# A change to a kernel

A Trainium2 kernel in raw Bass. Each change is traced through the code before it is run; then its result is given, and at the end why.

## The inputs

The reference program's inputs, by name, type and shape:

~~~text
x: float32 [16, 100, 256]
ctx_1024: float32 [16, 361, 256]
_lenS2: int32 [16]
L0_attn_qkv_w: float32 [256, 768]
L0_attn_qkv_b: float32 [768]
L0_attn_out_w: float32 [256, 256]
L0_attn_out_b: float32 [256]
L0_xattn_WQ: float32 [16, 256, 64]
L0_xattn_bQ: float32 [16, 64]
L0_xattn_WK: float32 [16, 256, 64]
L0_xattn_bK: float32 [16, 64]
L0_xattn_WV: float32 [16, 256, 64]
L0_xattn_bV: float32 [16, 64]
L0_xattn_WO: float32 [1024, 256]
L0_xattn_bO: float32 [256]
L0_ffn_router_w: float32 [256, 14]
L0_ffn_w1: float32 [14, 256, 512]
L0_ffn_b1: float32 [14, 512]
L0_ffn_w2: float32 [14, 512, 256]
L0_ffn_b2: float32 [14, 256]
~~~

## The kernel

This version passes the check below. Parts that the changes do not touch are left out, as marked.

~~~python
from contextlib import ExitStack
import numpy as np
import concourse.bass as bass
from concourse import mybir
F32 = mybir.dt.float32
F32R = mybir.dt.float32r
BF16 = mybir.dt.bfloat16
I32 = mybir.dt.int32
ALU = mybir.AluOpType
ACT = mybir.ActivationFunctionType
AX_X = mybir.AxisListType.X
B, T, D = 16, 100, 256
TK = 361
H = 16
HD = D // H
DK = 64
DC = H * DK
NE, F = 14, 512
P = 128
KC = D // P
GB = 4
NG = B // GB
GT = GB * T
UH = 4
UW = UH * T
UB = H // UH
NU = GB * UB
PAIRS = DC // P
EB = 6
MORE = (B * T - 1) // P
ET = -(-(NE + MORE) // EB)
SLOTS = 3
NEG = -1.0e6
EPS = 1e-5
OUT_OF_RANGE = 4096
class Signal:
    def __init__(self, sem, names):
        self.sem = sem
        self.place = {n: k + 1 for k, n in enumerate(names)}
        self.count = len(names)
    def value(self, turn, name):
        return turn * self.count + self.place[name]
    def at(self, turn, name):
        return self.sem, self.value(turn, name)
    def end(self, turn):
        return self.sem, turn * self.count + self.count
    def mark(self, instruction, name):
        assert name in self.place, name
        instruction.then_inc(self.sem, 1)
# ... lines 50 to 52 left out
        for own, kinds in (("self", OWN), ("rest", [k for k in PROJECTIONS if k not in OWN])):
# ... lines 54 to 59 left out
    def at(self, turn, step):
        return self.of_step[step].at(turn, step)
    def mark(self, instruction, step):
        self.of_step[step].mark(instruction, step)
    def ends(self, it, first):
        out = []
        for signal in dict.fromkeys(self.of_step.values()):
            ahead = [s for s in first if s in signal.place]
            out.append(signal.at(it + 1, ahead[-1]) if ahead else signal.end(it))
        return out
FIRST = [("xT", 0), ("qk", 0), ("rotary", 0), ("v", 0), ("qkT", 0), ("xT", 1)]
def self_placement():
    extra = {t: [] for t in range(NU + 10)}
    for j in range(1, GB):
        extra[UB * j - 4] += [("qk", j), ("rotary", j)]
        extra[UB * j - 2] += [("qkT", j)]
        extra[UB * j - 1] += [("v", j)] + ([("xT", j + 1)] if j + 1 < GB else [])
    for j, t in enumerate((4, 5, 8, 9)):
        extra[t] += [("cT", j)]
    for m, t in enumerate((9, 10, 13, 14, 17, 18, 21, 21)):
        extra[t] += [("K", m)]
    for t, half in ((16, (0, 0)), (17, (0, 1)), (19, (1, 0)), (21, (1, 1))):
        extra[t] += [("V",) + half]
    for j in range(GB):
        extra[UB * j + 8] = [("out", j)] + extra[UB * j + 8]
        extra[UB * j + 9] = [("norm1", j)] + extra[UB * j + 9]
        extra[UB * j + 10] = [("yT", j)] + extra[UB * j + 10]
    return extra
def cross_placement():
    extra = {t: [] for t in range(NU + 10)}
    for m in range(4, PAIRS):
        extra[m // 2 - 2] += [("Q", m)]
    for j in range(2, GB):
        extra[UB * j - 1] += [("V", j, 0)]
        extra[UB * j] += [("V", j, 1)]
    for j in range(GB):
        extra[UB * j + 8] += [("wo", j)]
        extra[UB * j + 9] += [("norm2", j)]
        extra[UB * j + 10] += [("rT", j)]
        extra[UB * j + 11] += [("logits", j)]
    extra[NU + 1] += FIRST[:1]
    extra[NU + 2] += FIRST[1:3]
    extra[NU + 5] = FIRST[3:5] + extra[NU + 5]
    extra[NU + 6] += FIRST[5:6]
    return extra
def attention_plan():
    def phase(unit0, extra):
        steps = []
        for t in range(NU + 10):
            if t < NU:
                steps.append(("scores", unit0 + t))
            if 0 <= t - 1 < NU:
                steps.append(("sums", unit0 + t - 1))
            steps += extra[t]
            if 0 <= t - 3 < NU:
                steps.append(("pv", unit0 + t - 3))
            if 0 <= t - 2 < NU:
                steps.append(("turn", unit0 + t - 2))
            if 0 <= t - 3 < NU and (t - 3) % 2:
                steps.append(("pv_out", (unit0 + t - 3) // 2))
        return steps
    return phase(0, self_placement()) + [("Q", m) for m in range(4)] + phase(NU, cross_placement()), FIRST
PROJECTIONS = ("xT", "qk", "v", "qkT", "cT", "K", "out", "yT", "V", "Q", "wo", "rT", "logits")
OWN = ("xT", "qk", "v", "qkT")
SPLIT = ("xT", "cT", "yT")
def post_ln_decoder(nc, x, ctx, lens, qkv_w, qkv_b, out_w, out_b, WQ, bQ, WK, bK, WV, bV, WO, bO,
                    router_w, w1, b1, w2, b2, out):
    freqs = np.power(np.float32(10000.0), np.arange(0, HD, 2, dtype=np.float32) / np.float32(HD)).astype(np.float32)
# ... lines 128 to 132 left out
    def const(name, a):
        return nc.inline_tensor(np.ascontiguousarray(a, np.float32), name=name).ap()
    c_ident = const("c_ident", np.eye(P))
    c_rotary = const("c_rotary", rotary_table)
    c_later = const("c_later", later)
    c_iota = const("c_iota", np.tile(np.arange(P), (P, 1)))
    c_own = const("c_own", own_head)
    c_before = const("c_before", np.triu(np.ones((T, T)), 1))
    c_experts_before = const("c_experts_before", np.tile(np.triu(np.ones((NE, NE)), 1).T.reshape(1, -1), (P, 1)))
    c_token = const("c_token", np.tile(np.arange(T)[:, None], (1, 1)))
    c_batch = const("c_batch", np.tile(np.arange(B)[None, :], (T, 1)))
    c_filled = const("c_filled", np.tile(P * (1 + np.arange(MORE))[None, :], (P, 1)))
    ctx_use = nc.dram_tensor("ctx_use", [B, T, D], F32, kind="Internal").ap()
    rows = nc.dram_tensor("token_rows", [B * T, D], F32, kind="Internal").ap()
    plan, first = attention_plan()
    bank_of = {s: k % 2 for k, s in enumerate([s for s in plan if s[0] in PROJECTIONS])}
    bank_order = [[s for s in bank_of if bank_of[s] == p] for p in range(2)]
    top = ExitStack()
    with top:
        def sem(name):
            return top.enter_context(nc.semaphore(name))
        def psum(name, dt=F32):
            return top.enter_context(nc.psum_tensor(name, [P, 512], dt))
        def sb(name, shape, dt=F32, stack=top):
            return stack.enter_context(nc.sbuf_tensor(name, shape, dt))
        bank = [psum(f"bank{k}") for k in range(8)]
        ident = sb("ident", [P, P])
        iota = sb("iota", [P, P])
        half_power = sb("half_power", [P, 1])
        logits_all = sb("logits_all", [T, B, NE])
        before = sb("before", [T, T])
        att = ExitStack()
        with att:
            def ab(name, shape, dt=F32):
                return sb(name, shape, dt, att)
# ... lines 168 to 211 left out
            added = ab("added", [T, D])
            stats = ab("stats", [T, 6])
            waiter = ab("waiter", [1, 1])
            mean_var = ab("mean_var", [T, 2])
            var_eps = ab("var_eps", [T, 1])
            rstd = ab("rstd", [T, 1])
            fix_a, fix_b = qX[:, 0, 0:D], qX[:, 1, 0:D]
            len_row = ab("len_row", [1, B], I32)
            sc_bank, pt_bank, pv_bank, pj_bank = bank[0:2], bank[2:4], bank[4:6], bank[6:8]
            small_in = sem("small_in")
            lens_in = sem("lens_in")
            raw_in = [sem(f"raw_in{k}") for k in range(2)]
            weights_hi = sem("weights_hi")
            weights_lo = sem("weights_lo")
            set_up = sem("set_up")
            ctx_copied = sem("ctx_copied")
            ctx_fixed = sem("ctx_fixed")
            fix_dma = [sem(f"fix_dma{b}") for b in range(B)]
            fix_step = [sem(f"fix_step{b}") for b in range(B)]
            x_in = sem("x_in")
            c_in = sem("c_in")
# ... lines 233 to 256 left out
            ln_done = Signal(sem("ln_done"), ln_names)
            mask_ready = Signal(sem("mask_ready"), list(range(GB)))
            BEFORE_LOOP = -1
            def turn_of(step, it):
                return it + 1 if step in first else it
            stage = kX[:, :, :, :, :].rearrange("p j m h t -> p (j m h t)")
            block = att.enter_context(nc.Block())
            HALF = GB * PAIRS * 2 * T // 2
            def stage_loads():
                def h(k, n, w):
                    return stage[:, (k % 2) * HALF:(k % 2) * HALF + n * w].rearrange("p (c w) -> p c w", c=n)
                loads = [
                    ([h(0, KC, 3 * D)], [qkv_w.rearrange("(c p) n -> p c n", p=P)]),
                    ([h(1, KC, D)], [out_w.rearrange("(c p) n -> p c n", p=P)]),
                ]
                for k, W in ((2, WK), (3, WV), (4, WQ)):
                    v = h(k, KC, DC)
                    loads.append((
                        [v[:, c, :].rearrange("p (h k) -> p h k", h=H) for c in range(KC)],
                        [W[:, c * P:(c + 1) * P, :].rearrange("h p k -> p h k") for c in range(KC)],
                    ))
                loads.append(([h(5, PAIRS, D)], [WO.rearrange("(m p) n -> p m n", p=P)]))
                return loads
            split_dst = [Wqkv, Wout, WKs, WVs, WQs, WOs]
            split_width = [KC * 3 * D, KC * D, KC * DC, KC * DC, KC * DC, PAIRS * D]
            raw_count = [1, 1, KC, KC, KC, 1]
            stage_pieces = [k + 1 for k in range(6)]
            def raw_value(k):
                return 16 * sum(raw_count[n] for n in range(k % 2, k + 1, 2))
            def flat(t):
                return t[:, :, :].rearrange("p c w -> p (c w)")
            def raw(k):
                return stage[:, (k % 2) * HALF:(k % 2) * HALF + split_width[k]]
            N_SMALL = 13 * 16
            @block.sync
            def _(sp):
                bc = lambda ap, n, w: ap.rearrange("(o n) -> o n", o=1).broadcast_to([n, w])
                sp.dma_start(len_row[:, :], lens.rearrange("(o n) -> o n", o=1)).then_inc(lens_in, 16)
                sp.dma_start(len_i[:, :], bc(lens, T, B)).then_inc(lens_in, 16)
                sp.dma_start(ctx_use, ctx[:, 0:T, :]).then_inc(ctx_copied, 16)
                for dst, src in (
                    (ident[:, :], c_ident), (iota[:, :], c_iota), (rotary[:, :], c_rotary),
                    (later_sb[:, :], c_later), (own[:, :], c_own), (before[:, :], c_before),
                    (qkv_bias[:, :], bc(qkv_b, T, 3 * D)), (out_bias[:, :], bc(out_b, T, D)),
                    (v_bias[:, :], bV.rearrange("(o h) k -> o (h k)", o=1).broadcast_to([T, DC])),
                    (o_bias[:, :], bc(bO, T, D)),
                    (q_bias[:, :], bQ.rearrange("(m two) k -> (two k) m", two=2)),
                    (k_bias[:, :], bK.rearrange("(m two) k -> (two k) m", two=2)),
                    (Wr[:, :, :], router_w.rearrange("(c p) e -> p c e", p=P)),
                ):
                    sp.dma_start(dst, src, allow_slow_non_contiguous=True).then_inc(small_in, 16)
                sp.dma_start(xs[:, :, :], x[0:GB].rearrange("b t d -> t b d")).then_inc(x_in, 16)
                for k, (dst, src) in enumerate(stage_loads()):
                    if k >= 2:
                        sp.wait_ge(weights_lo, stage_pieces[k - 2])
                    for d, s in zip(dst, src):
                        sp.dma_start(d, s).then_inc(raw_in[k % 2], 16)
                sp.wait_ge(ctx_fixed, 1)
                for g in range(NG):
                    if g:
                        sp.wait_ge(*pj_ready.at(g - 1, ("rT", GB - 1)))
                        sp.wait_ge(y_stored, 16 * GB * g)
                    sp.dma_start(cy[:, :, :], ctx_use[GB * g:GB * (g + 1)].rearrange("b t d -> t b d")).then_inc(c_in, 16)
                    sp.wait_ge(*pj_taken.at(g, ("out", GB - 1)))
                    b0 = GB * min(g + 1, NG - 1)
                    sp.dma_start(xs[:, :, :], x[b0:b0 + GB].rearrange("b t d -> t b d")).then_inc(x_in, 16)
                    for j in range(GB):
                        sp.wait_ge(*ln_done.at(g, ("wo", j)))
                        t0 = (g * GB + j) * T
                        sp.dma_start(rows[t0:t0 + T, :], cy[:, j, :]).then_inc(y_stored, 16)
                sp.wait_ge(y_stored, 16 * B)
            @block.gpsimd
            def _(pool):
                pool.memset(half_power[:, :], -0.5).then_inc(set_up, 1)
                pool.memset(vS[:, :, :, :], 0.0).then_inc(set_up, 1)
                pool.memset(kD[:, :, :, :, :], 0.0).then_inc(set_up, 1)
                pool.wait_ge(lens_in, 32)
                pool.wait_ge(ctx_copied, 16)
                for b in range(B):
                    length = pool.value_load(len_row[0:1, b:b + 1])
                    with pool.If(length <= 0):
                        step, dma = fix_step[b], fix_dma[b]
                        pool.memset(fix_b[:, :], 0.0).then_inc(step, 1)
                        pool.wait_ge(step, 1)
                        pool.dma_start(fix_a[:, :], ctx[b, 0:P, :]).then_inc(dma, 16)
                        pool.dma_start(fix_b[0:TK - 2 * P, :], ctx[b, 2 * P:TK, :]).then_inc(dma, 16)
                        pool.wait_ge(dma, 32)
                        pool.tensor_tensor(fix_b[:, :], fix_a[:, :], fix_b[:, :], ALU.add).then_inc(step, 1)
                        pool.wait_ge(step, 2)
                        pool.dma_start(fix_a[:, :], ctx[b, P:2 * P, :]).then_inc(dma, 16)
                        pool.wait_ge(dma, 48)
                        pool.tensor_tensor(fix_b[:, :], fix_a[:, :], fix_b[:, :], ALU.add).then_inc(step, 1)
                        pool.wait_ge(step, 3)
                        pool.partition_all_reduce(fix_a[:, :], fix_b[:, :], P, bass.bass_isa.ReduceOp.add).then_inc(step, 1)
                        pool.wait_ge(step, 4)
                        pool.tensor_scalar(fix_b[:, :], fix_a[:, :], 1.0 / TK, 0.0, ALU.mult, ALU.add).then_inc(step, 1)
                        pool.wait_ge(step, 5)
                        pool.dma_start(ctx_use[b], fix_b[0:T, :]).then_inc(dma, 16)
                        pool.wait_ge(dma, 64)
                pool.memset(fix_a[0:1, 2:3], 0.0).then_inc(ctx_fixed, 1)
                pool.wait_ge(small_in, N_SMALL)
                pool.wait_ge(weights_lo, 6)
                pool.memset(stage[:, :], 0.0).then_inc(set_up, 1)
                def do(step, it):
                    g = turn_of(step, it)
                    kind, n = step[0], step[1]
                    if kind == "rotary":
                        pool.wait_ge(*pj_ready.at(g, ("xT", n)))
                        x_biased.mark(pool.tensor_tensor(xs[:, n, :], xs[:, n, :], out_bias[:, :], ALU.add), n)
                    elif kind == "sums":
                        pool.wait_ge(*inv_ready.at(g, n))
                        s = n % SLOTS
                        v = probs[:, s, :].rearrange("p (h k) -> p h k", h=UH)
                        r = row_inv[:, s, :].unsqueeze(2).broadcast_to([T, UH, T])
                        probs_ready.mark(pool.tensor_tensor(v, v, r, ALU.mult), n)
                    elif kind in ("out", "wo"):
                        pool.wait_ge(*ln_eps.at(g, step))
                        ln_rstd.mark(pool.tensor_tensor(rstd[:, :], var_eps[:, :], half_power[0:T, :], ALU.pow), step)
                    elif kind == "yT":
                            pool.wait_ge(*pj_ready.at(g, ("yT", n)))
                            y1_biased.mark(pool.tensor_tensor(y1[:, n, :], y1[:, n, :], o_bias[:, :], ALU.add), n)
                for step in first:
                    do(step, BEFORE_LOOP)
                with pool.Fori(0, NG) as it:
                    for step in plan:
                        do(step, it)
            @block.scalar
            def _(act):
                for k in range(6):
                    act.wait_ge(raw_in[k % 2], raw_value(k))
                    act.copy(flat(split_dst[k][0]), raw(k)).then_inc(weights_hi, 1)
                act.wait_ge(small_in, N_SMALL)
                act.activation(ident_neg[:, :], ident[0:T, 0:T], ACT.Copy, scale=NEG).then_inc(set_up, 1)
                act.activation(q_bias_scaled[:, :], q_bias[:, :], ACT.Copy, scale=DK ** -0.5).then_inc(set_up, 1)
                act.wait_ge(lens_in, 32)
                act.copy(len_f[:, :], len_i[:, :]).then_inc(set_up, 1)
                act.wait_ge(set_up, 7)
                def do(step, it):
                    g = turn_of(step, it)
                    kind, n = step[0], step[1]
                    if kind in PROJECTIONS:
                        p = bank_of[step]
                        ps = pj_bank[p]
                    if kind in SPLIT:
# ... lines 401 to 446 left out
                    elif kind == "rT":
                        act.wait_ge(*pj_ready.at(g, step))
                        pj_taken.mark(act.copy(rT[:, :, :], ps[:, 0:KC * T].rearrange("p (c t) -> p c t", c=KC)), step)
                for step in first:
                    do(step, BEFORE_LOOP)
                with act.Fori(0, NG) as it:
                    for step in plan:
                        do(step, it)
                    for last in pj_ready.ends(it, first):
                        act.wait_ge(*last)
            @block.vector
            def _(dve):
                for k in range(6):
                    dve.wait_ge(weights_hi, k + 1)
                    dve.wait_ge(raw_in[k % 2], raw_value(k))
                    dve.tensor_tensor(flat(split_dst[k][1]), raw(k), flat(split_dst[k][0]).bitcast(F32), ALU.subtract).then_inc(weights_lo, 1)
                dve.wait_ge(small_in, N_SMALL)
                dve.wait_ge(set_up, 7)
                def moments(step, g, ps, residual):
                    pj_taken.mark(dve.tensor_tensor(added[:, :], ps, residual, ALU.add), step)
                    dve.wait_ge(*pj_taken.at(g, step))
# ... lines 468 to 472 left out
                    ln_eps.mark(dve.tensor_scalar(var_eps[:, :], mean_var[:, 1:2], EPS, None, ALU.add), step)
                def normalise(step, g, dst):
                    dve.wait_ge(*ln_rstd.at(g, step))
                    ln_done.mark(dve.tensor_scalar(dst, added[:, :], mean_var[:, 0:1], rstd[:, :], ALU.subtract, ALU.mult), step)
                def do(step, it):
                    g = turn_of(step, it)
                    kind, n = step[0], step[1]
                    if kind in PROJECTIONS:
                        p = bank_of[step]
                        ps = pj_bank[p]
                    if kind in SPLIT:
# ... lines 484 to 578 left out
                        dve.wait_ge(*pj_ready.at(g, step))
                        i = dve.tensor_copy(logits_all[:, bass.ds(g * GB + n, 1), :].rearrange("p o e -> p (o e)"), ps[0:T, 0:NE])
                        pj_taken.mark(i, step)
                for step in first:
                    do(step, BEFORE_LOOP)
                with dve.Fori(0, NG) as it:
                    for step in plan:
                        do(step, it)
                    for last in pj_ready.ends(it, first):
                        dve.wait_ge(*last)
                    dve.wait_ge(*probs_ready.end(it))
            @block.tensor
            def _(pe):
                pe.wait_ge(small_in, N_SMALL)
                pe.wait_ge(set_up, 7)
                pe.wait_ge(weights_lo, 6)
                def taken(turn, steps, but=None):
                    last = {}
                    for step in sorted(steps, key=lambda s: pj_taken.of_step[s].place[s]):
# ... lines 598 to 609 left out
                def do(step, it):
                    g = turn_of(step, it)
                    kind, n = step[0], step[1]
                    if kind in PROJECTIONS:
                        p = bank_of[step]
                        ps = pj_bank[p]
                        bank_before = [s for s in bank_order[p][:bank_order[p].index(step)] if s in first or it is not BEFORE_LOOP]
                        own_signal = None
                        if bank_before:
                            own_signal = pj_taken.of_step[bank_before[-1]]
                            pe.wait_ge(*own_signal.at(turn_of(bank_before[-1], it), bank_before[-1]))
                        needed = {"qk": [("xT", n)], "v": [("xT", n)], "logits": [("rT", n)],
                                  "K": [("cT", j) for j in range(GB)], "V": [("cT", j) for j in range(GB)],
                                  "Q": [("yT", j) for j in range(GB)]}.get(kind, [])
                        taken(g, needed, but=own_signal)
                    if kind in ("xT", "cT", "yT", "rT"):
                        if kind == "xT":
                            pe.wait_ge(x_in, g * 16 + 16)
                            src = xs[:, n, :]
                        elif kind == "cT":
                            pe.wait_ge(c_in, g * 16 + 16)
                            src = cy[:, n, :]
                        elif kind == "yT":
                            pe.wait_ge(*ln_done.at(g, ("out", n)))
# ... lines 634 to 728 left out
                                col = ((head // 2) % 4) * T
                                i = pe.matmul(ps[r:r + DK, col:col + T], vX[:, j % 2, head * DK:(head + 1) * DK], pt, start=True, stop=True)
                        pv_done.mark(i, n)
                for step in first:
                    do(step, BEFORE_LOOP)
                with pe.Fori(0, NG) as it:
                    for step in plan:
                        do(step, it)
                    for last in pj_taken.ends(it, first):
                        pe.wait_ge(*last)
        experts_block(nc, top, sem, sb, bank, ident, iota, half_power, before, logits_all, rows,
                      c_experts_before, c_token, c_batch, c_filled, w1, b1, w2, b2, out)
def experts_block(nc, top, sem, sb, bank, ident, iota, half_power, before, logits_all, rows,
                  c_experts_before, c_token, c_batch, c_filled, w1, b1, w2, b2, out):
    NX = EB * (ET + 1)
    FT = F // P
    EARLY = 2
# ... lines 746 to 845 left out
    RANKS = slice(0, B * NE)
    block = top.enter_context(nc.Block())
    @block.sync
    def _(sp):
        sp.dma_start(experts_before[:, :, :].rearrange("p a b -> p (a b)"), c_experts_before).then_inc(tables_in, 16)
        sp.dma_start(token_c[:, :], c_token).then_inc(tables_in, 16)
        sp.dma_start(batch_c[:, :], c_batch).then_inc(tables_in, 16)
        sp.dma_start(filled_c[:, :], c_filled).then_inc(tables_in, 16)
        for k in range(EB):
            sp.dma_start(w1s[:, k, :, :], w1[k].rearrange("(c p) f -> p c f", p=P)).then_inc(w1_in[k], 16)
            sp.dma_start(w2s[:, k, :, :], w2[k].rearrange("(c p) d -> p c d", p=P)).then_inc(w2_in[k], 16)
        for e in range(NE):
            sp.dma_start(b1c[:, e, :], b1[e].rearrange("(c p) -> p c", p=P), allow_slow_non_contiguous=True).then_inc(b_in, 16)
        sp.dma_start(b2r[:, :, :], b2.rearrange("(o e) d -> o e d", o=1).broadcast_to([P, NE, D])).then_inc(b_in, 16)
        sp.wait_ge(expert_ready, 2)
        with sp.Fori(1, ET) as g:
            used = sp.value_load(turn_used[0:1, bass.ds(g, 1)])
            with sp.If(used > 0):
                for k in range(EB):
                    e = sp.value_load(expert_i[0:1, bass.ds(g * EB + k, 1)], min_val=0, max_val=NE - 1)
                    sp.wait_ge(*fc1_ready.at(g - 1, k))
                    sp.dma_start(w1s[:, k, :, :], w1[bass.ds(e, 1)].rearrange("o (c p) f -> p (o c) f", p=P)).then_inc(w1_in[k], 16)
                    sp.wait_ge(*fc2_ready.at(g - 1, k))
                    sp.dma_start(w2s[:, k, :, :], w2[bass.ds(e, 1)].rearrange("o (c p) d -> p (o c) d", p=P)).then_inc(w2_in[k], 16)
    @block.tensor
    def _(pe):
        pe.wait_ge(route_set, 2)
        pe.wait_ge(chosen_ready, 1)
        flat = chosen[:, :, :].rearrange("t b e -> t (b e)")
        for b in range(B):
            i = pe.matmul(inv_bank[:, 0:NE], ones_b[:, :], chosen[:, b, :], start=(b == 0), stop=(b == B - 1))
        i.then_inc(ranked, 1)
        pe.matmul(rank_bank[0:T, RANKS], before_b[:, :], flat, start=True, stop=False, skip_group_check=True)
        for b in range(B - 1):
            later = B - 1 - b
            i = pe.matmul(rank_bank[0:T, (b + 1) * NE:B * NE].rearrange("t (b e) -> t b e", b=later), ones_b[:, 0:T],
                          chosen[:, b:b + 1, :].broadcast_to([T, later, NE]), start=False, stop=(b == B - 2), skip_group_check=True)
        i.then_inc(ranked, 1)
        pe.wait_ge(at_ready, 2)
        for b in range(B):
            i = pe.matmul(xT_bank[0][:, 0:6 * NX], at_row[:, b, :], at_blk[:, b, :, :].rearrange("t c n -> t (c n)"),
                          start=(b == 0), stop=(b == B - 1))
        i.then_inc(inverted, 1)
        def turn_x(k, turn, loaded):
            pe.wait_ge(x_loaded[k], loaded)
            for c in range(KC):
                i = pe.transpose(xT_bank[k % 2][:, c * P:(c + 1) * P], xin[k][:, c * P:(c + 1) * P], ident[:, :])
            xT_ready.mark(i, k)
        def fc2(k, g):
            pe.wait_ge(w2_in[k], g * 16 + 16)
            pe.wait_ge(*gelu_ready.at(g, k))
            pe.wait_ge(*y_free.at(g, k))
            for f in range(FT):
                i = pe.matmul(y_bank[k % 2][:, 0:D], hT[:, k, f, :], w2s[:, k, f, :], start=(f == 0), stop=(f == FT - 1))
            fc2_ready.mark(i, k)
        pe.wait_ge(index_ready, 3)
        for k in range(EARLY):
            turn_x(k, 0, 16)
        with pe.Fori(0, ET) as g:
            used = pe.value_load(turn_used[0:1, bass.ds(g, 1)])
            with pe.If(used > 0):
                for k in range(EB):
                    pe.wait_ge(w1_in[k], g * 16 + 16)
                    pe.wait_ge(*xT_taken.at(g, k))
                    for f in range(FT):
                        for c in range(KC):
                            i = pe.matmul(h_bank[k % 2][:, f * P:(f + 1) * P], w1s[:, k, c, f * P:(f + 1) * P], xTs[:, k, c, :],
                                          start=(c == 0), stop=(c == KC - 1))
                    fc1_ready.mark(i, k)
                    n = k + EARLY
                    turn_x(n % EB, g, g * 16 + (16 if n < EB else 32))
                    if k:
                        fc2(k - 1, g)
                fc2(EB - 1, g)
    @block.scalar
    def _(act):
        act.wait_ge(route_set, 1)
        act.copy(before_b[:, :], before[:, :]).then_inc(route_set, 1)
        act.wait_ge(shift_ready, 1)
        act.activation(logit_exp[:, :, :], logit_shift[:, :, :], ACT.Exp).then_inc(logit_exp_ready, 1)
        act.wait_ge(b_in, 16 * (NE + 1))
        act.wait_ge(expert_ready, 2)
        def take_x(k, turn):
            act.wait_ge(*xT_ready.at(turn, k))
            xT_taken.mark(act.copy(xTs[:, k, :, :].rearrange("p c t -> p (c t)"), xT_bank[k % 2][:, 0:D]), k)
        for k in range(EARLY):
            take_x(k, 0)
        with act.Fori(0, ET) as g:
            used = act.value_load(turn_used[0:1, bass.ds(g, 1)])
            with act.If(used > 0):
                for k in range(EB):
                    e = act.value_load(expert_i[0:1, bass.ds(g * EB + k, 1)], min_val=0, max_val=NE - 1)
                    act.wait_ge(*fc1_ready.at(g, k))
                    for f in range(FT):
                        i = act.activation(hT[:, k, f, :], h_bank[k % 2][:, f * P:(f + 1) * P], ACT.Gelu,
                                           bias=b1c[:, bass.ds(e, 1), f:f + 1].rearrange("p o f -> p (o f)"))
                    gelu_ready.mark(i, k)
                    n = k + EARLY
                    take_x(n % EB, g if n < EB else g + 1)
        with act.Fori(0, ET) as g:
            used = act.value_load(turn_used[0:1, bass.ds(g, 1)])
            with act.If(used > 0):
                for k in range(EB):
                    act.wait_ge(out_stored[k], g * 16 + 32)
                act.copy(stored_mark[:, bass.ds(g, 1)], ident[0:1, 0:1])
    @block.gpsimd
    def _(pool):
        pool.memset(ones_b[:, :], 1.0).then_inc(route_set, 1)
        for k in range(EB):
            pool.dma_start(res[k][:, 0:MORE], c_filled).then_inc(out_stored[k], 16)
        pool.wait_ge(gate_ready, 3)
        pool.wait_ge(blocks_marked, 1)
        for c in range(2):
            i = pool.tensor_tensor(at_blk[:, :, 3 + c, :], at_blk[:, :, 0, :],
                                   gate_part[:, c, :].unsqueeze(2).broadcast_to([T, B, NX]), ALU.mult)
        i.then_inc(at_ready, 1)
        def gather(k, blk, copied, count):
            pool.tensor_copy(load_x[k][:, :], load_i[:, bass.ds(blk, 1)]).then_inc(copied, 1)
            pool.wait_ge(index_ready, 3)
            pool.wait_ge(copied, count)
            pool.indirect_dma_start(out=xin[k][:, :], out_offset=None, in_=rows,
                                    in_offset=bass.IndirectOffsetOnAxis(ap=load_x[k][:, :], axis=0)).then_inc(x_loaded[k], 16)
        pool.wait_ge(index_ready, 3)
        for k in range(EB):
            gather(k, k, first_x_ready, k + 1)
        with pool.Fori(0, ET) as g:
            used = pool.value_load(turn_used[0:1, bass.ds(g, 1)])
            with pool.If(used > 0):
                for k in range(EB):
                    pool.wait_ge(*ve_ready.at(g, k))
                    rs_ready.mark(pool.tensor_tensor(rs[:, k % 2, :], ve[:, k % 2, :], half_power[:, :], ALU.pow), k)
                    pool.wait_ge(out_stored[k], g * 16 + 16)
                    store_x_ready.mark(pool.tensor_copy(store_x[k][:, :], store_i[:, bass.ds(g * EB + k, 1)]), k)
                    count = pool.snap(store_x_ready.value(g, k))
                    pool.wait_ge(index_ready, 3)
                    pool.wait_ge(store_x_ready.sem, count)
                    pool.wait_ge(res_ready.sem, count)
                    pool.indirect_dma_start(out=out.rearrange("b t d -> (b t) d"), out_offset=bass.IndirectOffsetOnAxis(ap=store_x[k][:, :], axis=0),
                                            in_=res[k][:, :], in_offset=None, bounds_check=B * T - 1, oob_is_err=False).then_inc(out_stored[k], 16)
                    pool.wait_ge(*y_summed.at(g, k))
                    gather(k, g * EB + (EB + k), load_x_ready.sem, load_x_ready.value(g, k))
# ... lines 987 to 1079 left out
_INS = ["x", "ctx_1024", "_lenS2", "L0_attn_qkv_w", "L0_attn_qkv_b", "L0_attn_out_w", "L0_attn_out_b",
        "L0_xattn_WQ", "L0_xattn_bQ", "L0_xattn_WK", "L0_xattn_bK", "L0_xattn_WV", "L0_xattn_bV",
        "L0_xattn_WO", "L0_xattn_bO", "L0_ffn_router_w", "L0_ffn_w1", "L0_ffn_b1", "L0_ffn_w2", "L0_ffn_b2"]
_OUTS = [((B, T, D), "float32")]
def kernel(**inputs):
# ... lines 1085 to 1090 left out
    for name in _INS:
        a = _np.ascontiguousarray(inputs[name])
        arrays[f"in_{name}_dram"] = a
        args.append(nc.dram_tensor(f"in_{name}_dram", a.shape, _mybir.dt.from_np(a.dtype), kind="ExternalInput").ap())
    for i, (shape, dtype) in enumerate(_OUTS):
        dt = _mybir.dt.from_np(_np.dtype(dtype))
        args.append(nc.dram_tensor(f"out_{i}_dram", shape, dt, kind="ExternalOutput").ap())
# ... lines 1098 to 1102 left out
~~~

## The check

Each version is built for the chip and then run in the instruction-level simulator with its race detector on. The run must end, and the outputs must be finite and agree with the reference within bounds. A version can fail by a data race, a semaphore race, a deadlock, NaN or inf, wrong values, a read of memory that it has not written, or a refusal by the build. The simulator fills memory that was never written with NaN and refuses most reads of bytes that still belong to an earlier tile.

## Change 1, to the kernel above

~~~diff
--- before.py
+++ after.py
@@ -102,7 +102,7 @@
     extra[NU + 5] = FIRST[3:5] + extra[NU + 5]
     extra[NU + 6] += FIRST[5:6]
     return extra
-def attention_plan():
+def attention_plan(splits=()):
     def phase(unit0, extra):
         steps = []
         for t in range(NU + 10):
@@ -118,9 +118,15 @@
             if 0 <= t - 3 < NU and (t - 3) % 2:
                 steps.append(("pv_out", (unit0 + t - 3) // 2))
         return steps
-    return phase(0, self_placement()) + [("Q", m) for m in range(4)] + phase(NU, cross_placement()), FIRST
+    extra = self_placement()
+    for k, t in enumerate(splits):
+        extra[t] = [("split", EARLY_PIECES + k)] + extra[t]
+    return phase(0, extra) + [("Q", m) for m in range(4)] + phase(NU, cross_placement())
 PROJECTIONS = ("xT", "qk", "v", "qkT", "cT", "K", "out", "yT", "V", "Q", "wo", "rT", "logits")
 OWN = ("xT", "qk", "v", "qkT")
+EARLY_PIECES = 3
+SPLIT_STEPS = (3, 4, 6, 7, 9, 10, 12, 13)
+PIECES = {"qk": 2, "v": 2, "out": 3, "K": 5, "V": 7, "Q": 9, "wo": 11}
 SPLIT = ("xT", "cT", "yT")
 def post_ln_decoder(nc, x, ctx, lens, qkv_w, qkv_b, out_w, out_b, WQ, bQ, WK, bK, WV, bV, WO, bO,
                     router_w, w1, b1, w2, b2, out):
@@ -142,9 +148,10 @@
     c_token = const("c_token", np.tile(np.arange(T)[:, None], (1, 1)))
     c_batch = const("c_batch", np.tile(np.arange(B)[None, :], (T, 1)))
     c_filled = const("c_filled", np.tile(P * (1 + np.arange(MORE))[None, :], (P, 1)))
-    ctx_use = nc.dram_tensor("ctx_use", [B, T, D], F32, kind="Internal").ap()
+    ctx_mean = nc.dram_tensor("ctx_mean", [B, T, D], F32, kind="Internal").ap()
     rows = nc.dram_tensor("token_rows", [B * T, D], F32, kind="Internal").ap()
-    plan, first = attention_plan()
+    plan, first = attention_plan(), FIRST
+    first_turn_plan = attention_plan(splits=SPLIT_STEPS)
     bank_of = {s: k % 2 for k, s in enumerate([s for s in plan if s[0] in PROJECTIONS])}
     bank_order = [[s for s in bank_of if bank_of[s] == p] for p in range(2)]
     top = ExitStack()
@@ -215,16 +222,18 @@
             mean_var = ab("mean_var", [T, 2])
             var_eps = ab("var_eps", [T, 1])
             rstd = ab("rstd", [T, 1])
-            fix_a, fix_b = qX[:, 0, 0:D], qX[:, 1, 0:D]
+            keys_flat = kX[:, :, :, :, :].rearrange("p j m h t -> p (j m h t)")
+            fix_a, fix_b = keys_flat[:, 0:D], keys_flat[:, D:2 * D]
             len_row = ab("len_row", [1, B], I32)
             sc_bank, pt_bank, pv_bank, pj_bank = bank[0:2], bank[2:4], bank[4:6], bank[6:8]
             small_in = sem("small_in")
+            late_in = sem("late_in")
             lens_in = sem("lens_in")
-            raw_in = [sem(f"raw_in{k}") for k in range(2)]
+            raw_in = [sem(f"raw_in{k}") for k in range(3)]
             weights_hi = sem("weights_hi")
             weights_lo = sem("weights_lo")
             set_up = sem("set_up")
-            ctx_copied = sem("ctx_copied")
+            late_set = sem("late_set")
             ctx_fixed = sem("ctx_fixed")
             fix_dma = [sem(f"fix_dma{b}") for b in range(B)]
             fix_step = [sem(f"fix_step{b}") for b in range(B)]
@@ -257,66 +266,81 @@
             ln_done = Signal(sem("ln_done"), ln_names)
             mask_ready = Signal(sem("mask_ready"), list(range(GB)))
             BEFORE_LOOP = -1
+            def first_turn(it):
+                return isinstance(it, int)
+            first_of_kind = [("qk", 0), ("v", 0), ("out", 0), ("K", 0), ("V", 0, 0), ("Q", 0), ("wo", 0)]
             def turn_of(step, it):
                 return it + 1 if step in first else it
-            stage = kX[:, :, :, :, :].rearrange("p j m h t -> p (j m h t)")
             block = att.enter_context(nc.Block())
-            HALF = GB * PAIRS * 2 * T // 2
-            def stage_loads():
-                def h(k, n, w):
-                    return stage[:, (k % 2) * HALF:(k % 2) * HALF + n * w].rearrange("p (c w) -> p c w", c=n)
-                loads = [
-                    ([h(0, KC, 3 * D)], [qkv_w.rearrange("(c p) n -> p c n", p=P)]),
-                    ([h(1, KC, D)], [out_w.rearrange("(c p) n -> p c n", p=P)]),
-                ]
-                for k, W in ((2, WK), (3, WV), (4, WQ)):
-                    v = h(k, KC, DC)
-                    loads.append((
-                        [v[:, c, :].rearrange("p (h k) -> p h k", h=H) for c in range(KC)],
-                        [W[:, c * P:(c + 1) * P, :].rearrange("h p k -> p h k") for c in range(KC)],
-                    ))
-                loads.append(([h(5, PAIRS, D)], [WO.rearrange("(m p) n -> p m n", p=P)]))
-                return loads
-            split_dst = [Wqkv, Wout, WKs, WVs, WQs, WOs]
-            split_width = [KC * 3 * D, KC * D, KC * DC, KC * DC, KC * DC, PAIRS * D]
-            raw_count = [1, 1, KC, KC, KC, 1]
-            stage_pieces = [k + 1 for k in range(6)]
-            def raw_value(k):
-                return 16 * sum(raw_count[n] for n in range(k % 2, k + 1, 2))
-            def flat(t):
-                return t[:, :, :].rearrange("p c w -> p (c w)")
+            def pieces():
+                out = []
+                def add(parts, cut, source):
+                    out.append((cut(parts[0]), cut(parts[1]), source))
+                for c in range(KC):
+                    add(Wqkv, lambda t: t[:, c, :], [qkv_w[c * P:(c + 1) * P, :]])
+                add(Wout, lambda t: t[:, :, :].rearrange("p c w -> p (c w)"), [out_w.rearrange("(c p) n -> p c n", p=P)])
+                for parts, W in ((WKs, WK), (WVs, WV), (WQs, WQ)):
+                    for c in range(KC):
+                        add(parts, lambda t: t[:, c, :], [W[:, c * P:(c + 1) * P, :].rearrange("h p k -> p h k")])
+                for c in range(2):
+                    m = slice(c * PAIRS // 2, (c + 1) * PAIRS // 2)
+                    add(WOs, lambda t: t[:, m, :].rearrange("p c w -> p (c w)"), [WO.rearrange("(m p) n -> p m n", p=P)[:, m, :]])
+                return out
+            weight_pieces = pieces()
+            slots = qX[:, :, :].rearrange("p m t -> p (m t)")[:, 0:3 * DC].rearrange("p (s w) -> p s w", s=3)
             def raw(k):
-                return stage[:, (k % 2) * HALF:(k % 2) * HALF + split_width[k]]
-            N_SMALL = 13 * 16
+                return slots[:, k % 3, 0:weight_pieces[k][0].shape[1]]
+            def raw_there(k):
+                return raw_in[k % 3], 16 * (k // 3 + 1)
+            N_SMALL = 5 * 16
+            N_LATE = 8 * 16
             @block.sync
             def _(sp):
+                def load_piece(k):
+                    if k >= 3:
+                        sp.wait_ge(weights_lo, k - 2)
+                    source = weight_pieces[k][2][0]
+                    target = raw(k)
+                    if len(source.shape) == 3:
+                        target = target.rearrange("p (c w) -> p c w", c=source.shape[1])
+                    sp.dma_start(target, source).then_inc(raw_in[k % 3], 16)
                 bc = lambda ap, n, w: ap.rearrange("(o n) -> o n", o=1).broadcast_to([n, w])
                 sp.dma_start(len_row[:, :], lens.rearrange("(o n) -> o n", o=1)).then_inc(lens_in, 16)
                 sp.dma_start(len_i[:, :], bc(lens, T, B)).then_inc(lens_in, 16)
-                sp.dma_start(ctx_use, ctx[:, 0:T, :]).then_inc(ctx_copied, 16)
+                sp.dma_start(ident[:, :], c_ident).then_inc(small_in, 16)
+                sp.dma_start(xs[:, :, :], x[0:GB].rearrange("b t d -> t b d")).then_inc(x_in, 16)
+                for k in range(EARLY_PIECES - 1):
+                    load_piece(k)
                 for dst, src in (
-                    (ident[:, :], c_ident), (iota[:, :], c_iota), (rotary[:, :], c_rotary),
-                    (later_sb[:, :], c_later), (own[:, :], c_own), (before[:, :], c_before),
+                    (rotary[:, :], c_rotary), (own[:, :], c_own),
                     (qkv_bias[:, :], bc(qkv_b, T, 3 * D)), (out_bias[:, :], bc(out_b, T, D)),
+                ):
+                    sp.dma_start(dst, src).then_inc(small_in, 16)
+                load_piece(EARLY_PIECES - 1)
+                for dst, src in (
+                    (later_sb[:, :], c_later), (iota[:, :], c_iota), (before[:, :], c_before),
                     (v_bias[:, :], bV.rearrange("(o h) k -> o (h k)", o=1).broadcast_to([T, DC])),
                     (o_bias[:, :], bc(bO, T, D)),
+                    (k_bias[:, :], bK.rearrange("(m two) k -> (two k) m", two=2)),
                     (q_bias[:, :], bQ.rearrange("(m two) k -> (two k) m", two=2)),
-                    (k_bias[:, :], bK.rearrange("(m two) k -> (two k) m", two=2)),
                     (Wr[:, :, :], router_w.rearrange("(c p) e -> p c e", p=P)),
                 ):
-                    sp.dma_start(dst, src, allow_slow_non_contiguous=True).then_inc(small_in, 16)
-                sp.dma_start(xs[:, :, :], x[0:GB].rearrange("b t d -> t b d")).then_inc(x_in, 16)
-                for k, (dst, src) in enumerate(stage_loads()):
-                    if k >= 2:
-                        sp.wait_ge(weights_lo, stage_pieces[k - 2])
-                    for d, s in zip(dst, src):
-                        sp.dma_start(d, s).then_inc(raw_in[k % 2], 16)
+                    sp.dma_start(dst, src, allow_slow_non_contiguous=True).then_inc(late_in, 16)
                 sp.wait_ge(ctx_fixed, 1)
                 for g in range(NG):
                     if g:
                         sp.wait_ge(*pj_ready.at(g - 1, ("rT", GB - 1)))
                         sp.wait_ge(y_stored, 16 * GB * g)
-                    sp.dma_start(cy[:, :, :], ctx_use[GB * g:GB * (g + 1)].rearrange("b t d -> t b d")).then_inc(c_in, 16)
+                    for j in range(GB):
+                        b = g * GB + j
+                        length = sp.value_load(len_row[0:1, b:b + 1])
+                        with sp.If(length <= 0):
+                            sp.dma_start(cy[:, j, :], ctx_mean[b]).then_inc(c_in, 16)
+                        with sp.Else():
+                            sp.dma_start(cy[:, j, :], ctx[b, 0:T, :]).then_inc(c_in, 16)
+                    if g == 0:
+                        for k in range(EARLY_PIECES, len(weight_pieces)):
+                            load_piece(k)
                     sp.wait_ge(*pj_taken.at(g, ("out", GB - 1)))
                     b0 = GB * min(g + 1, NG - 1)
                     sp.dma_start(xs[:, :, :], x[b0:b0 + GB].rearrange("b t d -> t b d")).then_inc(x_in, 16)
@@ -329,9 +353,7 @@
             def _(pool):
                 pool.memset(half_power[:, :], -0.5).then_inc(set_up, 1)
                 pool.memset(vS[:, :, :, :], 0.0).then_inc(set_up, 1)
-                pool.memset(kD[:, :, :, :, :], 0.0).then_inc(set_up, 1)
                 pool.wait_ge(lens_in, 32)
-                pool.wait_ge(ctx_copied, 16)
                 for b in range(B):
                     length = pool.value_load(len_row[0:1, b:b + 1])
                     with pool.If(length <= 0):
@@ -351,15 +373,16 @@
                         pool.wait_ge(step, 4)
                         pool.tensor_scalar(fix_b[:, :], fix_a[:, :], 1.0 / TK, 0.0, ALU.mult, ALU.add).then_inc(step, 1)
                         pool.wait_ge(step, 5)
-                        pool.dma_start(ctx_use[b], fix_b[0:T, :]).then_inc(dma, 16)
+                        pool.dma_start(ctx_mean[b], fix_b[0:T, :]).then_inc(dma, 16)
                         pool.wait_ge(dma, 64)
                 pool.memset(fix_a[0:1, 2:3], 0.0).then_inc(ctx_fixed, 1)
+                pool.memset(keys_flat, 0.0).then_inc(late_set, 1)
                 pool.wait_ge(small_in, N_SMALL)
-                pool.wait_ge(weights_lo, 6)
-                pool.memset(stage[:, :], 0.0).then_inc(set_up, 1)
                 def do(step, it):
                     g = turn_of(step, it)
                     kind, n = step[0], step[1]
+                    if first_turn(it) and step == ("cT", 0):
+                        pool.wait_ge(late_in, N_LATE)
                     if kind == "rotary":
                         pool.wait_ge(*pj_ready.at(g, ("xT", n)))
                         x_biased.mark(pool.tensor_tensor(xs[:, n, :], xs[:, n, :], out_bias[:, :], ALU.add), n)
@@ -375,25 +398,35 @@
                     elif kind == "yT":
                             pool.wait_ge(*pj_ready.at(g, ("yT", n)))
                             y1_biased.mark(pool.tensor_tensor(y1[:, n, :], y1[:, n, :], o_bias[:, :], ALU.add), n)
+                def turn(steps, it):
+                    for step in steps:
+                        do(step, it)
                 for step in first:
                     do(step, BEFORE_LOOP)
-                with pool.Fori(0, NG) as it:
-                    for step in plan:
-                        do(step, it)
+                turn(first_turn_plan, 0)
+                with pool.Fori(1, NG) as it:
+                    turn(plan, it)
             @block.scalar
             def _(act):
-                for k in range(6):
-                    act.wait_ge(raw_in[k % 2], raw_value(k))
-                    act.copy(flat(split_dst[k][0]), raw(k)).then_inc(weights_hi, 1)
+                def split(k):
+                    act.wait_ge(*raw_there(k))
+                    act.copy(weight_pieces[k][0], raw(k)).then_inc(weights_hi, 1)
+                for k in range(EARLY_PIECES):
+                    split(k)
                 act.wait_ge(small_in, N_SMALL)
-                act.activation(ident_neg[:, :], ident[0:T, 0:T], ACT.Copy, scale=NEG).then_inc(set_up, 1)
-                act.activation(q_bias_scaled[:, :], q_bias[:, :], ACT.Copy, scale=DK ** -0.5).then_inc(set_up, 1)
-                act.wait_ge(lens_in, 32)
-                act.copy(len_f[:, :], len_i[:, :]).then_inc(set_up, 1)
-                act.wait_ge(set_up, 7)
+                act.wait_ge(set_up, 2)
                 def do(step, it):
                     g = turn_of(step, it)
                     kind, n = step[0], step[1]
+                    if first_turn(it) and step == ("cT", 0):
+                        act.activation(ident_neg[:, :], ident[0:T, 0:T], ACT.Copy, scale=NEG).then_inc(late_set, 1)
+                        act.wait_ge(lens_in, 32)
+                        act.copy(len_f[:, :], len_i[:, :]).then_inc(late_set, 1)
+                        act.wait_ge(late_in, N_LATE)
+                        act.activation(q_bias_scaled[:, :], q_bias[:, :], ACT.Copy, scale=DK ** -0.5).then_inc(late_set, 1)
+                        act.wait_ge(late_set, 4)
+                    if kind == "split":
+                        split(n)
                     if kind in PROJECTIONS:
                         p = bank_of[step]
                         ps = pj_bank[p]
@@ -447,21 +480,26 @@
                     elif kind == "rT":
                         act.wait_ge(*pj_ready.at(g, step))
                         pj_taken.mark(act.copy(rT[:, :, :], ps[:, 0:KC * T].rearrange("p (c t) -> p c t", c=KC)), step)
-                for step in first:
-                    do(step, BEFORE_LOOP)
-                with act.Fori(0, NG) as it:
-                    for step in plan:
+                def turn(steps, it):
+                    for step in steps:
                         do(step, it)
                     for last in pj_ready.ends(it, first):
                         act.wait_ge(*last)
+                for step in first:
+                    do(step, BEFORE_LOOP)
+                turn(first_turn_plan, 0)
+                with act.Fori(1, NG) as it:
+                    turn(plan, it)
             @block.vector
             def _(dve):
-                for k in range(6):
+                def split(k):
                     dve.wait_ge(weights_hi, k + 1)
-                    dve.wait_ge(raw_in[k % 2], raw_value(k))
-                    dve.tensor_tensor(flat(split_dst[k][1]), raw(k), flat(split_dst[k][0]).bitcast(F32), ALU.subtract).then_inc(weights_lo, 1)
+                    dve.wait_ge(*raw_there(k))
+                    dve.tensor_tensor(weight_pieces[k][1], raw(k), weight_pieces[k][0].bitcast(F32), ALU.subtract).then_inc(weights_lo, 1)
+                for k in range(EARLY_PIECES):
+                    split(k)
                 dve.wait_ge(small_in, N_SMALL)
-                dve.wait_ge(set_up, 7)
+                dve.wait_ge(set_up, 2)
                 def moments(step, g, ps, residual):
                     pj_taken.mark(dve.tensor_tensor(added[:, :], ps, residual, ALU.add), step)
                     dve.wait_ge(*pj_taken.at(g, step))
@@ -477,6 +515,11 @@
                 def do(step, it):
                     g = turn_of(step, it)
                     kind, n = step[0], step[1]
+                    if first_turn(it) and step == ("cT", 0):
+                        dve.wait_ge(late_in, N_LATE)
+                        dve.wait_ge(late_set, 4)
+                    if kind == "split":
+                        split(n)
                     if kind in PROJECTIONS:
                         p = bank_of[step]
                         ps = pj_bank[p]
@@ -579,19 +622,21 @@
                         dve.wait_ge(*pj_ready.at(g, step))
                         i = dve.tensor_copy(logits_all[:, bass.ds(g * GB + n, 1), :].rearrange("p o e -> p (o e)"), ps[0:T, 0:NE])
                         pj_taken.mark(i, step)
-                for step in first:
-                    do(step, BEFORE_LOOP)
-                with dve.Fori(0, NG) as it:
-                    for step in plan:
+                def turn(steps, it):
+                    for step in steps:
                         do(step, it)
                     for last in pj_ready.ends(it, first):
                         dve.wait_ge(*last)
                     dve.wait_ge(*probs_ready.end(it))
+                for step in first:
+                    do(step, BEFORE_LOOP)
+                turn(first_turn_plan, 0)
+                with dve.Fori(1, NG) as it:
+                    turn(plan, it)
             @block.tensor
             def _(pe):
                 pe.wait_ge(small_in, N_SMALL)
-                pe.wait_ge(set_up, 7)
-                pe.wait_ge(weights_lo, 6)
+                pe.wait_ge(set_up, 2)
                 def taken(turn, steps, but=None):
                     last = {}
                     for step in sorted(steps, key=lambda s: pj_taken.of_step[s].place[s]):
@@ -610,10 +655,15 @@
                 def do(step, it):
                     g = turn_of(step, it)
                     kind, n = step[0], step[1]
+                    if first_turn(it) and step == ("cT", 0):
+                        pe.wait_ge(late_in, N_LATE)
+                        pe.wait_ge(late_set, 4)
+                    if first_turn(it) and step in first_of_kind:
+                        pe.wait_ge(weights_lo, PIECES[kind])
                     if kind in PROJECTIONS:
                         p = bank_of[step]
                         ps = pj_bank[p]
-                        bank_before = [s for s in bank_order[p][:bank_order[p].index(step)] if s in first or it is not BEFORE_LOOP]
+                        bank_before = [s for s in bank_order[p][:bank_order[p].index(step)] if s in first or not (first_turn(it) and it < 0)]
                         own_signal = None
                         if bank_before:
                             own_signal = pj_taken.of_step[bank_before[-1]]
@@ -627,7 +677,7 @@
                             pe.wait_ge(x_in, g * 16 + 16)
                             src = xs[:, n, :]
                         elif kind == "cT":
-                            pe.wait_ge(c_in, g * 16 + 16)
+                            pe.wait_ge(c_in, g * (16 * GB) + 16 * GB)
                             src = cy[:, n, :]
                         elif kind == "yT":
                             pe.wait_ge(*ln_done.at(g, ("out", n)))
@@ -729,13 +779,16 @@
                                 col = ((head // 2) % 4) * T
                                 i = pe.matmul(ps[r:r + DK, col:col + T], vX[:, j % 2, head * DK:(head + 1) * DK], pt, start=True, stop=True)
                         pv_done.mark(i, n)
-                for step in first:
-                    do(step, BEFORE_LOOP)
-                with pe.Fori(0, NG) as it:
-                    for step in plan:
+                def turn(steps, it):
+                    for step in steps:
                         do(step, it)
                     for last in pj_taken.ends(it, first):
                         pe.wait_ge(*last)
+                for step in first:
+                    do(step, BEFORE_LOOP)
+                turn(first_turn_plan, 0)
+                with pe.Fori(1, NG) as it:
+                    turn(plan, it)
         experts_block(nc, top, sem, sb, bank, ident, iota, half_power, before, logits_all, rows,
                       c_experts_before, c_token, c_batch, c_filled, w1, b1, w2, b2, out)
 def experts_block(nc, top, sem, sb, bank, ident, iota, half_power, before, logits_all, rows,
~~~

### Trace

1. Hunks in order.
- `attention_plan(splits)` prepends `("split", 3+k)` to self steps t = 3,4,6,7,9,10,12,13 and now returns only the plan. `PIECES` gives `weights_lo` thresholds.
- `ctx_use` becomes `ctx_mean` (DRAM). `first_turn_plan` is new.
- `fix_a`, `fix_b` move from `qX` to `kX` (`keys_flat`). New are `late_in`, a third `raw_in`, and `late_set`. `ctx_copied` goes.
- Weight staging moves from two halves of `kX` to three slots in `qX`, with 11 pieces.
- Sync: constants are split over `small_in` and `late_in`, and `cy` is loaded per batch through If/Else.
- Pool: the `kD` memset goes, and the `stage` memset becomes `keys_flat` on `late_set`.
- ACT, DVE, PE: set-up waits become `set_up` 2 plus gates at `("cT", 0)`. Turn 0 is unrolled and the loops start at 1. `c_in` counts 64 per turn.

2. Plan and banks. `bank_of` is built from `plan`, which has no split. `"split"` is not in `PROJECTIONS`, so `pj_bank` choices and signal places stay. Turn 0 differs only by the eight splits. No printed branch of PE or Pool matches `split`.

3. Piece shapes. Pieces 0,1 are Wqkv rows of 768; 2 is Wout, 2*256 = 512; 3,4 WK, 5,6 WV, 7,8 WQ are 1024 each; 9,10 are WO, 4*256 = 1024. The count is 11, and 3 + 8 splits = 11. `add` calls `cut` at once, so the lambdas read the current `c` and `m`. The source `h p k -> p h k` is [128,16,64], and `c=source.shape[1]` = 16 gives target [128,16,64]. Wout gives c=2, w=256 and WO gives c=4, w=256. All match.

4. Does `qX` hold 3*DC = 3072 elements? Its declaration is left out. The cross queries are 8 pairs by GT = 400 tokens, which would be 3200. As to dtype, sync DMA cannot cast. `kX` already took f32 weights by sync DMA, and `qX` already took the f32 context mean arithmetic. Nothing printed shows a different dtype.

5. Slot reuse. Piece 3 goes to slot 0 after `weights_lo` 1, which is DVE's subtract of piece 0. DVE waits `weights_hi` 1 first, so the ACT read has ended too. Piece 6 waits `weights_lo` 4 (piece 3 split), and piece 10 waits 8 (piece 7, same slot 1). `raw_there(k)` is `16*(k//3+1)`: piece 0 is 16, piece 3 is 32, piece 10 is 64 on `raw_in[1]` (pieces 1,4,7,10). One DMA per semaphore is in flight, so no partial count of another can fill it.

6. Are weights ready for PE? `qk` and `v` wait for 2, `out` for 3, K for 5 (splits at t=3,4; K at 9), V for 7 (t=6,7; V at 16), Q for 9 (t=9,10), wo for 11 (t=12,13). `first_turn(-1)` is true, so `("qk",0)` in `first` waits as well. DVE's increment follows its wait on `weights_hi`, so the hi parts are covered.

7. Does Q's evacuation overwrite slots still read? Q waits only for `weights_lo` 9, while pieces 9 and 10 occupy slots 0 and 1. PE's Q also takes `needed = [("yT", j) ...]`, with j=3 at t = 4*3+10 = 22. DVE reaches its share of that yT, and `moments` for `("out",3)` at t=20, after split 10 at t=13. The Trainium skill states that ACT and DVE queues are strict FIFO. The Q wait chain passes through DVE work later than split 10, and that DVE work waited on ACT's copy. Closed.

8. Deadlock around sync? It loads pieces 0,1, five small constants, piece 2 and eight late constants, then waits `ctx_fixed`. Pool reaches that with only `lens_in` 32 and its own DMAs. After `cy` for g=0, pieces 3 to 5 need counts 1 to 3 from the prologue. Piece 6 needs split 3 at t=3, and piece 10 needs split 7 at t=9. No split waits on a later plan step. Only then comes `("out",3)`, needed at t=20. No cycle.

9. Counts. `small_in` has ident, rotary, own, qkv_bias, out_bias: 5*16. `late_in` has later, iota, before, v_bias, o_bias, k_bias, q_bias, Wr: 8*16. `set_up` is half_power and vS: 2. `late_set` is Pool 1 plus ACT 3: 4. ACT issues its three before its own wait, and Pool's comes before its loop. PE and DVE gating at cT0 blocks none of these.

10. Fix buffers in `kX`. Staging no longer uses `kX`. Pool waits `dma` 64 before moving on, then memsets `fix_a[0:1,2:3]` and `keys_flat`. The first K write is at t=9, after `late_set` 4 on ACT and DVE. The overlapping memsets touch partition 0, served by the same Q7 core in order.

11. Context load. For length <= 0, sync reads `ctx_mean[b]` after `ctx_fixed` 1, which follows Pool's DMA wait. Otherwise it reads `ctx` directly, and unwritten `ctx_mean` rows are never read. `len_row` is covered, since Pool waited `lens_in` 32 before `ctx_fixed`. Each branch adds 16. PE waits 64 for g=0, 128 for g=1, 256 for g=3, a full total each time. Loads for g=1 follow `("rT",3)` of turn 0 and `y_stored` 64, so no early increments mix in. `DRAM` WAW is gone with `ctx_copied`.

12. Are late constants read before cT0 at t=4? q, k, v, o biases and Wr belong to Q, K, V, yT and logits. `later_sb`, `ident_neg`, `iota` and `len_f` look like the masks of cross attention: keys are cut to `ctx[:, 0:T]` of 361, which needs a causal mask there. The scores and mask lines are left out. A self-phase use at t=0 would be unordered, but no printed line shows one.

13. `kD` loses its zero fill. Previously the memset ran beside unordered sync staging in `kX`, so `kD` is not that storage. Does anything fill all of `kD`? Its writer is left out. `own` (`c_own`, own_head) stays in `small_in`, ready before qkT, consistent with keys multiplied by a head mask that writes zeros itself. If the writer filled only diagonal blocks, PE would read memory that was never written. This stays open on unseen lines.

14. Unrolled turn. `bank_before` now tests `first_turn(it) and it < 0`, so turn 0 uses all predecessors, and -1 only those in `first`. `ends(0, first)` gives turn-1 places for the signals that hold FIRST steps, met by the FIRST steps closing turn 0, and the end of turn 0 for the others. `Fori(1, NG)` continues with g=1. Pool's `half_power` read follows `ln_eps` from DVE, which waited `set_up` 2.

15. Weighing. No printed line yields a certain fault. The riskiest new access is the staging in `qX` up to t=13, closed by `"Q": [("yT", j) ...]` behind DVE's split order. The residual risk is the removed `kD` memset and the later arrival of `later_sb`. The forecast is a pass.

Verdict before the run: it passes the check (chance of passing: 75 in 100).

### Result

The version failed with a data race.

~~~text
RaceCondition: Single-core race (core 0)
WRITE(kX) without proper synchronization with prior op WRITE(kX) which is Pool instruction #7, but this WRITE is only synchronized with Pool instructions through #4.
Prior Instruction I-635 :  PL Memset out=[dt.float32@kX_set+2:[[6400, 1], [1, 1]]] mode=Const constant=0  update:S[ctx_fixed]++1
Current Instruction I-637 :  PL Memset out=[dt.float32@kX_set:[[6400, 128], [1, 6400]]] mode=Const constant=0  update:S[late_set]++1
~~~

## Why change 1 failed

Another version passed the same check. Against the failing version:

~~~diff
--- before.py
+++ after.py
@@ -219,6 +219,7 @@
             added = ab("added", [T, D])
             stats = ab("stats", [T, 6])
             waiter = ab("waiter", [1, 1])
+            fixed_mark = ab("fixed_mark", [1, 1])
             mean_var = ab("mean_var", [T, 2])
             var_eps = ab("var_eps", [T, 1])
             rstd = ab("rstd", [T, 1])
@@ -375,7 +376,7 @@
                         pool.wait_ge(step, 5)
                         pool.dma_start(ctx_mean[b], fix_b[0:T, :]).then_inc(dma, 16)
                         pool.wait_ge(dma, 64)
-                pool.memset(fix_a[0:1, 2:3], 0.0).then_inc(ctx_fixed, 1)
+                pool.memset(fixed_mark[:, :], 0.0).then_inc(ctx_fixed, 1)
                 pool.memset(keys_flat, 0.0).then_inc(late_set, 1)
                 pool.wait_ge(small_in, N_SMALL)
                 def do(step, it):
~~~

The message names two neighbouring Pool instructions, I-635 and I-637. The change makes `fix_a` equal `keys_flat[:, 0:D]`, so `pool.memset(fix_a[0:1, 2:3], 0.0).then_inc(ctx_fixed, 1)` writes partition 0, element 2 of `kX`, printed as `kX_set+2`. The added `pool.memset(keys_flat, 0.0).then_inc(late_set, 1)` then writes all 6400 elements on 128 partitions, that element included. No `wait_ge` stands between them. The rule comes from the message: the second write must be synchronised with prior Pool instruction #7, but is synchronised only through #4. Program order on Pool does not count.

Before the change the marker lay in `qX`. The memset of `stage`, which is `kX`, touched other bytes and came after waits on `small_in` and `weights_lo`.

The repair's `fixed_mark` tile takes the marker out of `kX`. No order is added; the overlap itself is gone, which cures the pair.

For this pair only the checker objects. Both operands start at partition 0, so partition 0 belongs to core 0 in both, and the Trainium skill's GPSIMD page says a core starts instruction N+1 when its share of N is finished. Both memsets also store 0.0, so either order leaves the same bytes. The chip is not run.

The trace in hindsight. Step 10 went wrong. It found the very pair and closed it with "The overlapping memsets touch partition 0, served by the same Q7 core in order." That describes the chip and says nothing of a semaphore. The check names a race detector, and the printed Pool code itself waits between dependent neighbours: `pool.wait_ge(step, 1)` to `pool.wait_ge(step, 5)`. Setting the `ctx_fixed` and `late_set` lines side by side shows one shared element and no wait. The step assumed that same-core order satisfies the detector.

Step 15 then ranked the `qX` staging, the `kD` memset and `later_sb` as the risks and left this pair out. Step 13 kept the removed `kD` memset open as a possible read of unwritten memory; the passing version also lacks that memset and passes, so in the simulator it was no fault. The same holds for the later arrival of `later_sb` in step 12.

To carry over. When a scratch view is moved onto a buffer that the same Pool queue clears next, list each pair of Pool instructions with shared bytes of which at least one writes, and put a wait or an explicit drain between them or take one off the shared bytes, even for a one-element marker, because this race detector does not accept Pool program order.
